# A change to a kernel

A Trainium2 kernel in raw Bass. Each change is traced through the code before it is run; then its result is given, and at the end why.

## The inputs

From the reference program:

~~~python
kernel_name = 'mk_gnn_resnorm_d4_gnn_r32_032b86'
~~~

The reference program's inputs, by name, type and shape:

~~~text
x: float32 [3125, 32]
src: int32 [100000]
dst: int32 [100000]
edge_attr_3: float32 [100000, 3]
edge_attr_32: float32 [100000, 32]
edge_attr_4: float32 [100000, 4]
edge_attr_5: float32 [100000, 5]
edge_weight: float32 [100000]
edge_weight1: float32 [100000, 1]
L1_gnn_W: float32 [6, 8, 8]
L2_gnn_W1: float32 [32, 64]
L2_gnn_b1: float32 [64]
L2_gnn_W2: float32 [64, 256]
L2_gnn_b2: float32 [256]
L2_gnn_si_w0: float32 [8, 8]
L2_gnn_si_w1: float32 [8, 8]
L3_gnn_Wq: float32 [32, 32]
L3_gnn_Wk: float32 [32, 32]
L3_gnn_Wv: float32 [32, 32]
L3_gnn_Wo: float32 [32, 32]
~~~

## The kernel

This version passes the check below. Parts that the changes do not touch are left out, as marked.

~~~python
from contextlib import ExitStack
import math
import numpy as np
import concourse.bass as bass
from concourse import mybir
F32 = mybir.dt.float32
I32 = mybir.dt.int32
BF16 = mybir.dt.bfloat16
ALU = mybir.AluOpType
ACT = mybir.ActivationFunctionType
AX = mybir.AxisListType
N, E, D = 3125, 100000, 32
P = 125
TE = E // P
T = 20
B = 2 * T
ITERS = TE // B
L = 128
H = -(-N // L)
NPAD = L * H
# ... lines 21 to 23 left out
HEADS, DH = 4, 8
HID = 64
GW = 15 * M
# ... lines 27 to 30 left out
A, C, S = 7, 4, 3
Q = 4
LOOK = [2, 1, 0, 2]
# ... lines 34 to 39 stand in the diff
    def __init__(self, eng, sem):
        self.eng, self.sem, self.count, self.loop = eng, sem, 0, None
    def step(self, inst):
        inst.then_inc(self.sem, 1)
        self.count += 1
    def settle(self):
        if self.loop:
            i, per, first, _ = self.loop
            self.eng.wait_ge(self.sem, (i - first) * per + self.count)
        else:
            self.eng.wait_ge(self.sem, self.count)
    def enter(self, i, per, first=0):
        self.loop = (i, per, first, self.count)
    def leave(self, iters):
        _, per, _, base = self.loop
        assert self.count - base == per, (self.count - base, per)
        self.count, self.loop = base + iters * per, None
def gnn_kernel(nc, x, src, dst, ea3, ea32, ea4, ea5, ew, ew1, w_tp, w_mlp1, b_mlp1, w_mlp2,
               b_mlp2, si0, si1, wq, wk, wv, wo, out):
    ctx = ExitStack()
    with ctx:
        def sb(name, shape, dt=F32):
            return ctx.enter_context(nc.sbuf_tensor(name, shape, dt))
        def sem(name):
            return ctx.enter_context(nc.semaphore(name))
# ... lines 65 to 74 left out
        bounds = dram("bounds", (1, NPAD + 1))
        big = sb("big", [128, 25600])
# ... lines 77 to 93 left out
        at += Q * P
        sh5_flat = big[:, at:at + TE * 5]
        sh5 = sh5_flat.rearrange("p (t c) -> p t c", c=5)
        at += TE * 5
# ... lines 98 to 105 stand in the diff
        quad = big[:, 0:9 * TE].rearrange("p (t c) -> p t c", c=9)
        xT = big[:, 0:NPAD]
        vals = big[:, :].rearrange("p (t c) -> p t c", c=D)
        xg = sb("xg", [128, B * GW])
# ... lines 110 to 116 left out
        squares = xg[:, 3800:3800 + H * D].rearrange("p (h c) -> p h c", h=H)
        ends = xg[:, 0:H * RW]
        si_s = xg[:, 1280:1280 + H * D].rearrange("p (h c) -> p h c", h=H)
        fwd = xg[:, 0:HEADS * TE].rearrange("p (h t) -> p h t", h=HEADS)
# ... lines 121 to 128 stand in the diff
        msg = work[:, 0:B * D].rearrange("p (t c) -> p t c", c=D)
        tmp = work[:, B * D:B * D + T * 24].rearrange("p (t c) -> p t c", c=24)
        tmp2 = work[:, B * D + T * 24:B * D + 2 * T * 24].rearrange("p (t c) -> p t c", c=24)
        shx = work[:, B * D + 2 * T * 24:B * D + 2 * T * 24 + 4 * T].rearrange("p (t c) -> p t c", c=4)
# ... lines 133 to 138 stand in the diff
        sh3 = sh3_flat.rearrange("p (t c) -> p t c", c=3)
        table = sb("table", [128, A, Q * P], F16)
        parts = sb("parts", [128, A, S, C * D], BF16)
        rc_f = sb("rc", [128, 2 * 2 * Q * P])
        rc = [rc_f[:, s_ * 1000:(s_ + 1) * 1000].bitcast(F16).rearrange("p (a e) -> p a e", a=2) for s_ in range(2)]
# ... lines 144 to 149 left out
        cval = sb("cval", [128, 3])
        spill = sb("spill", [128, NPAD])
        keep = sb("keep", [128, TE])
        neg = sb("neg", [128, TE + 1])
        dst_i = neg[:, 0:TE].bitcast(I32)
        idx = [sb(f"idx{s}", [128, T], I32) for s in range(2)]
        carry = sb("carry", [128, RW])
        before = sb("before", [128, 8], I32)
# ... lines 158 to 160 left out
        has = sb("has", [128, H])
        end_c = sb("end_c", [128, H])
        start_c = sb("start_c", [128, H])
        end_i = sb("end_i", [128, H], I32)
        start_i = sb("start_i", [128, H], I32)
        tot = sb("tot", [128, H])
        hist = sb("hist", [128, H])
        cum = sb("cum", [128, H])
        dots = sb("dots", [128, T, M])
        inits = sb("inits", [128, 2 * HEADS])
# ... lines 171 to 178 stand in the diff
        ident = sb("ident", [128, 128])
        last_l = sb("last_l", [128, 128])
        wmix = sb("wmix", [D, GW])
        w1blk = sb("w1blk", [128, Q, 128])
# ... lines 183 to 190 left out
        bank = [ctx.enter_context(nc.psum_tensor(f"bank{i}", [128, 512], F32)) for i in range(8)]
# ... lines 192 to 196 left out
        s_ew = sem("edge_weight_loaded")
# ... lines 198 to 206 left out
        s_hidx = sem("end_rows_ready")
        s_begun = sem("gathers_begun")
        s_acc = sem("sums_ready")
# ... lines 210 to 216 stand in the diff
        v_done = sem("vector_done")
        s_tail = sem("vector_to_tensor")
        s_tback = sem("tensor_to_vector")
        s_bnd = sem("bounds_written")
        s_bld = sem("bounds_loaded")
        s_gidx = sem("node_indices_ready")
# ... lines 223 to 258 left out
        s_lk = sem("candidates_summed")
        s_mk = sem("candidates_masked")
        s_lp = sem("rows_turned")
        s_lc = sem("looked_up_rows_copied")
# ... lines 263 to 267 left out
        WBANKS = [0, 1, 2, 7]
        TQ = T // 4
        PAIRS = T // 2
        def rep(ap, dims):
            return ap.unsqueeze(len(ap.shape)).broadcast_to(dims)
        RC0 = [0, 16 * ITERS, 0, 2 * 16 * ITERS]
        wlist = [(wmix[0:M, 0:M], w_tp[0, :, :]), (wmix[0:M, 7 * M:8 * M], w_tp[2, :, :])]
        for c, first, comps in ((1, 1, (0, 1, 2)), (3, 4, (0, 1, 2)), (4, 8, (1, 2, 0, 1)), (5, 12, (0, 1, 2))):
# ... lines 276 to 291 left out
        def _(sp):
            dst2 = dst.rearrange("(p t) -> p t", p=P)
            src2 = src.rearrange("(p t) -> p t", p=P)
            sums_v = sums.rearrange("(p t) c -> p t c", p=P)
# ... lines 296 to 302 stand in the diff
            sp.wait_ge(s_prev0, 1)
            sp.dma_start(before[1:P, 0:1], dst2[0:P - 1, TE - 1:TE], allow_slow_non_contiguous=True).then_inc(s_prev, 16)
            sp.dma_start(before[0:P, 1:2], dst2[:, 0:1], allow_slow_non_contiguous=True).then_inc(s_prev, 16)
            def node_rows(l):
                if l == 1:
                    sp.wait_ge(s_pc, NG)
                    sp.dma_start(node_g.rearrange("(h l) c -> l h c", l=L), nodeout).then_inc(s_nw, 16)
                elif l == 2:
                    sp.wait_ge(s_xn, 2)
                    sp.dma_start(node_x.rearrange("(h l) c -> l h c", l=L), xn[:, :, :]).then_inc(s_nw, 16)
                else:
                    sp.wait_ge(s_pc, 3 * NG)
                    sp.dma_start(node_kv.rearrange("(h l) c -> l h c", l=L), kvout).then_inc(s_nw, 16)
                    sp.dma_start(node_q.rearrange("(h l) c -> l h c", l=L), qout).then_inc(s_nw, 16)
            for l in range(4):
# ... lines 318 to 329 left out
                def rc_in(i, s):
                    n = Q * LOOK[l] * P
                    if not isinstance(i, int):
                        sp.wait_ge(s_mk, i * (2 * LOOK[l]) + (LOOKED[l] + (s - 1) * LOOK[l]))
                    sp.dma_start(rc[s][:, :, 0:n],
# ... lines 335 to 340 stand in the diff
                        if l == 0 and s == 1 and isinstance(i, int):
                            sp.wait_ge(s_rcc, 16)
# ... lines 343 to 349 stand in the diff
                                sp.wait_ge(s_eft[s], i)
                            sp.dma_start(ef[0:P, s, :], ef_v[:, bass.ds((i * B + s * T) * D, T * D)]).then_inc(s_ef[s], 16)
                        if l == 3 and s == 0:
                            if not isinstance(i, int):
                                sp.wait_ge(s_qu, i)
                            sp.dma_start(qs[0:P, :, :].rearrange("p t c -> p (t c)"),
                                         qs_v[:, bass.ds(i * (B * D), B * D)]).then_inc(s_ql, 16)
                def sums_out(i):
                    sp.wait_ge(s_acc, i + (l * ITERS + 1))
                    sp.dma_start(sums_v[:, bass.ds(i * B, B), :], acc[0:P, :, :]).then_inc(s_sum, 16)
                loads(0)
                with sp.Fori(1, ITERS) as i:
                    loads(i)
                    if l < 3:
# ... lines 364 to 377 stand in the diff
                for s in range(2):
                    sp.wait_ge(s_acc3[s], i + 1)
                    sp.dma_start(sums3_v[:, bass.ds((i * 2 + s) * EB, EB), :], accs[s][0:P, :, :]).then_inc(s_sum3[s], 16)
            sp.wait_ge(s_xn, 4)
            sp.dma_start(out[0:L * HF, :].rearrange("(h l) c -> l h c", l=L), xn[:, 0:HF, :]).then_inc(s_out, 16)
            sp.dma_start(out[L * HF:N, :], xn[0:REST, HF, :]).then_inc(s_out, 16)
            sp.wait_ge(s_out, 32)
        @block.gpsimd
        def _(pool):
            pool.iota(iota_i[:, :], [[1, L]], base=0, channel_multiplier=0).then_inc(s_iota, 1)
            pool.iota(before[:, 2:3], [[0, 1]], base=TE, channel_multiplier=TE).then_inc(s_iota, 1)
            pool.iota(start_i[:, :], [[L, H]], base=DUMP, channel_multiplier=1).then_inc(s_iota, 1)
# ... lines 390 to 405 left out
            for l in range(4):
                if l:
                    pool.wait_ge(s_nw, (16, 32, 64)[l - 1])
                if l == 3:
                    pool.indirect_dma_start(qcarry[0:P, :], None, node_q,
                                            bass.IndirectOffsetOnAxis(ap=before[0:P, 1:2], axis=0)).then_inc(s_qg, 16)
                    pool.wait_ge(s_qz, 16 * ZERO_DMAS)
                    for h in range(H):
# ... lines 414 to 420 stand in the diff
                        if l == 3:
                            pool.wait_ge(s_val[s], i + 1)
                        pool.sem_inc(s_begun, 1)
                        for t in range(GATHERED[l]):
# ... lines 425 to 430 stand in the diff
                    pool.wait_ge(s_sum, (l + 1) * ITERS * 16)
                else:
                    for s in range(2):
                        pool.wait_ge(s_sum3[s], TE // EB // 2 * 16)
                w = SWID[l]
                for h in range(H):
                    pool.indirect_dma_start(ends[:, h * w:(h + 1) * w], None, sums if l < 3 else sums3,
                                            bass.IndirectOffsetOnAxis(ap=end_i[:, h:h + 1], axis=0)).then_inc(s_end, 16)
        @block.vector
        def _(vec):
# ... lines 441 to 477 left out
            def split(l):
# ... lines 479 to 485 left out
                for k in range(S):
# ... lines 487 to 490 left out
                    if k < S - 1:
                        for hs, a, c0, c1 in views:
                            from_ = (xn[:, hs, :] if k == 0 else rest[:, hs, :]).rearrange("p (c a) f -> p c a f", a=a)
                            ch.step(vec.tensor_tensor(rest[:, hs, :].rearrange("p (c a) f -> p c a f", a=a), from_,
# ... lines 495 to 541 stand in the diff
                    vec.wait_ge(s_sum, i * 16 + l * (ITERS * 16))
                for f in range(D):
                    ch.step(vec.tensor_tensor_scan(acc[0:P, :, f], keep[0:P, bass.ds(i * B, B)], msg[0:P, :, f],
                                                   carry[0:P, f:f + 1], ALU.mult, ALU.add))
                ch.settle()
                vec.tensor_copy(carry[0:P, 0:D], acc[0:P, B - 1, :]).then_inc(s_acc, 1)
                vec.wait_ge(s_acc, i + (l * ITERS + 1))
            def looked_up(l, s, i):
                vec.wait_ge(s_lc, i * (2 * LOOK[l]) + (LOOKED[l] + (s + 1) * LOOK[l]))
            def gathered(l, s, i):
# ... lines 552 to 613 stand in the diff
                ch.step(vec.tensor_scalar(wmix[:, M:8 * M], wmix[:, M:8 * M], 1 / math.sqrt(3), None, ALU.mult))
                ch.step(vec.tensor_scalar(wmix[:, 8 * M:12 * M], wmix[:, 8 * M:12 * M], 1 / math.sqrt(6), None, ALU.mult))
                for n, c in ((0, alpha), (1, alpha), (2, alpha / math.sqrt(3)), (3, alpha)):
                    ch.step(vec.tensor_scalar(w2v[:, :, n * M:(n + 1) * M], w2v[:, :, n * M:(n + 1) * M], c, None, ALU.mult))
# ... lines 618 to 624 stand in the diff
                vec.wait_ge(s_end, (l + 1) * H * 16)
                ch.step(vec.tensor_tensor(rows, rows, rep(has[:, :], [L, H, w]), ALU.mult))
# ... lines 627 to 667 left out
            def mixed(i, last):
                for s in range(2):
                    col = i * B + s * T
                    here = slice(s * T, (s + 1) * T)
                    r, m = rows1[0:P, here, :], msg[0:P, here, :]
                    sh = sh3[0:P, bass.ds(col, T), :]
                    ta, tb = tmp[0:P, :, :], tmp2[0:P, :, :]
# ... lines 675 to 682 stand in the diff
                                              rep(sh, [P, T, 3, M]), ALU.mult))
                    ch.settle()
                    ch.step(vec.tensor_reduce(dots[0:P, :, :], ta.rearrange("p t (k o) -> p t o k", k=3), AX.X, ALU.add))
                    ch.step(vec.tensor_tensor(m[:, :, M:D], m[:, :, M:D], tb, ALU.add))
# ... lines 687 to 695 left out
                    for j in range(3):
# ... lines 697 to 705 left out
                        ch.step(vec.tensor_tensor(m[:, :, M:D], m[:, :, M:D], t_, ALU.add))
# ... lines 707 to 713 stand in the diff
                                          xn[:, :, M:D].rearrange("p h (o k) -> p h k o", k=3),
                                          rows[:, :, M:D].rearrange("p h (k o) -> p h k o", k=3), ALU.add))
# ... lines 716 to 720 left out
            def weighed(i, last):
                for s in range(2):
                    col = i * B + s * T
# ... lines 724 to 741 left out
                    vec.tensor_tensor(pr[:, :, :, 5 * M:6 * M], w[:, :, :, 3 * M:4 * M],
                                      rep(v[:, :, :, 2], [P, T, M, M]), ALU.mult).then_inc(s_use[2][s], 1)
# ... lines 744 to 751 left out
                    ch.step(vec.tensor_tensor(m[:, :, 0:M], m[:, :, 0:M], rd[:, :, 2 * M:3 * M], ALU.add))
                    ch.step(vec.tensor_tensor(m[:, :, M:D], m[:, :, M:D], tmp2[0:P, :, :], ALU.add))
# ... lines 754 to 760 stand in the diff
            vec.wait_ge(s_pc, 2 * NG)
            ch.step(vec.tensor_tensor(xn[:, :, :], xn[:, :, :], si_s[:, :, :], ALU.add))
# ... lines 763 to 769 left out
            def scored(i, last):
# ... lines 771 to 777 left out
                ch.step(vec.memset(beforef[:, 3:4], 0.0))
# ... lines 779 to 785 stand in the diff
                    ch.settle()
                    vec.tensor_reduce(sc[0:P, :, bass.ds(i * B + s * T, T)].rearrange("p h t -> p t h"),
# ... lines 788 to 795 stand in the diff
                for h in range(HEADS):
                    ch.step(vec.tensor_tensor_scan(fwd[0:P, h, :], neg[0:P, 0:TE], sc[0:P, h, :],
                                                   first_f(h), ALU.add, ALU.max))
                    ch.step(vec.tensor_tensor_scan(bwd[0:P, h, ::-1], neg[0:P, TE:0:-1], sc[0:P, h, ::-1],
                                                   first_b(h), ALU.add, ALU.max))
            for s in range(2):
                vec.wait_ge(s_val[s], ITERS + 1)
# ... lines 803 to 873 left out
        def _(pe):
            def spilled(l):
                w, cols = SWID[l], SCOL[l]
                if l < 3:
                    pe.wait_ge(s_acc, (l + 1) * ITERS)
                    state = carry[0:P, 0:D]
                else:
                    pe.wait_ge(s_acc3[1], TE // EB // 2)
                    state = accs[1][0:P, EB - 1, :]
                for h in range(H):
                    n, c = (0, h) if h < cols else (1, h - cols)
# ... lines 885 to 930 stand in the diff
                    if g < NG:
                        if g >= 2:
                            pe.wait_ge(s_tc, call * NG + g - 1)
                        for k in range(min(4, H - 4 * g)):
                            last = pe.transpose(bank[3 + g % 2][0:D, k * L:(k + 1) * L], rows[:, 4 * g + k, :], ident[:, :])
                        last.then_inc(s_tp, 1)
                    if g:
# ... lines 938 to 941 left out
                        for k in range(min(4, H - 4 * j)):
                            h = 4 * j + k
                            last = pe.matmul(bank[5 + j % 2][:, k * w:(k + 1) * w], xT[0:D, h * L:(h + 1) * L], weights,
                                             start=True, stop=True)
                        last.then_inc(s_pj, 1)
            pe.wait_ge(s_const, 2)
            pe.wait_ge(s_rcf, 1)
            for b in range(8):
                if b >= 2:
                    pe.wait_ge(s_rcc, 2 * (b - 1))
# ... lines 952 to 969 stand in the diff
            pe.wait_ge(s_xn, 1)
# ... lines 971 to 978 left out
            with pe.Fori(0, ITERS) as i:
                for s in range(2):
                    pe.wait_ge(s_ef[s], i * 16 + 16)
                    for g in range(TQ):
                        place = bank[3][:, g * P:(g + 1) * P] if g < 4 else bank[4][:, 0:P]
                        last = pe.transpose(place, ef[0:P, s, g * 4 * D:(g + 1) * 4 * D], ident[0:P, 0:P])
# ... lines 985 to 990 left out
                    for k in range(Q):
                        last = pe.matmul(bank[3][:, k * P:(k + 1) * P], w1blk[:, k, :], efT[:, 4 * P:5 * P], start=True, stop=True)
                    last.then_inc(s_hp, 1)
                    pe.wait_ge(s_hc, i * 10 + (5 * s + 5))
                    for j in range(PAIRS):
                        if j >= 4:
                            pe.wait_ge(s_wc, i * (2 * PAIRS) + (s * PAIRS + j - 3))
                        for r in range(2):
                            g, k = divmod(2 * j + r, Q)
                            h_ = hid[:, k, g * P:(g + 1) * P] if g < 4 else hid_last[:, k, :]
                            last = pe.matmul(bank[WBANKS[(s * PAIRS + j) % 4]][0:P, r * 256:(r + 1) * 256], h_, w2[:, :],
# ... lines 1002 to 1008 left out
            pe.wait_ge(s_tail, 3)
            for k in range(4):
                last = pe.transpose(bank[0][0:HEADS, k * 128:k * 128 + P], packed[0:P, k, :], ident[0:P, 0:P])
            last.then_inc(s_tback, 1)
            pe.wait_ge(s_tail, 4)
            pe.transpose(bank[0][0:P, 0:HEADS], fT[:, 4, 0:P], ident[0:HEADS, 0:HEADS])
            pe.transpose(bank[0][0:P, HEADS:2 * HEADS], fT[:, 6, 0:P], ident[0:HEADS, 0:HEADS]).then_inc(s_tback, 1)
            spilled(3)
            pe.wait_ge(s_attn, 1)
# ... lines 1018 to 1023 stand in the diff
            act.dma_start(sh5_flat[0:P, :], ea5.rearrange("(p t) c -> p (t c)", p=P)).then_inc(s_attr, 16)
            for b in range(8):
                act.wait_ge(s_rct, 2 * b + 2)
                for a in range(2):
                    act.copy(turned[0:100, b, a, :], bank[5 + b % 2][0:100, a * 128:a * 128 + P]).then_inc(s_rcc, 1)
            act.wait_ge(s_wclr, 7)
            act.dma_start(xn[:, 0:HF, :], x[0:L * HF, :].rearrange("(h l) c -> l h c", l=L)).then_inc(s_x, 16)
            act.dma_start(xn[0:REST, HF, :], x[L * HF:N, :]).then_inc(s_x, 16)
# ... lines 1032 to 1037 left out
            def copies(l, i, s):
                for g in range(LOOK[l]):
                    w = stacks[l].shape[1]
                    n = i * (2 * LOOK[l]) + (LOOKED[l] + s * LOOK[l] + g)
                    t = s * T + GATHERED[l] + g * Q
                    act.wait_ge(s_use[l][s], i + 1)
                    act.wait_ge(s_lp, n + 1)
                    act.copy([rows0, rows1, None, rows3][l][0:P, t:t + Q, :],
                             bank[5 + (s * LOOK[l] + g) % 2][0:P, 0:Q * w].rearrange("p (t c) -> p t c", c=w)).then_inc(s_lc, 1)
# ... lines 1047 to 1049 left out
            def evacuate(call):
                w = PROJ[call]
                for g in range(NG + 1):
                    if g < NG:
                        n = min(4, H - 4 * g)
                        act.wait_ge(s_tp, call * NG + g + 1)
                        act.copy(xT[0:D, 4 * g * L:(4 * g + n) * L], bank[3 + g % 2][0:D, 0:n * L]).then_inc(s_tc, 1)
                    if g:
# ... lines 1058 to 1064 left out
                        elif call == 2:
                            act.copy(kvout[:, hs, :], got[:, :, 0:KV])
# ... lines 1067 to 1073 stand in the diff
            for c in range(C):
# ... lines 1075 to 1136 left out
~~~

## The check

Each version is built for the chip and then run in the instruction-level simulator with its race detector on. The run must end, and the outputs must be finite and agree with the reference within bounds. A version can fail by a data race, a semaphore race, a deadlock, NaN or inf, wrong values, a read of memory that it has not written, or a refusal by the build. The simulator fills memory that was never written with NaN and refuses most reads of bytes that still belong to an earlier tile.

## Change 1, to the kernel above

~~~diff
--- before.py
+++ after.py
@@ -34,6 +34,8 @@
 LOOKED = [2 * ITERS * sum(LOOK[:l]) for l in range(5)]
 GATHERED = [T - Q * g for g in LOOK]
 F16 = mybir.dt.float16
+K = 32
+NB, TB = E // K, TE // K
 BIG = 1e30
 DUMP = E
 class Chain:
@@ -98,8 +100,11 @@
         zero = big[:, at:at + 800]
         at += 800
         assert at <= 25600
-        lo_le = big[:, 0:T * L // 2].bitcast(BF16).rearrange("p (t c) -> p t c", c=L)
-        hi_eq = big[:, 1280:1280 + T * H // 2].bitcast(BF16).rearrange("p (t c) -> p t c", c=H)
+        lo_le = big[:, 0:TB * L // 2].bitcast(BF16).rearrange("p (t c) -> p t c", c=L)
+        hi_eq = big[:, 1600:1600 + TB * H // 2 + 1].bitcast(BF16)[:, 0:TB * H].rearrange("p (t c) -> p t c", c=H)
+        next_b = big[:, 6400:6400 + NPAD]
+        block_i = big[:, 9600:9600 + H * K].bitcast(I32).rearrange("p (h k) -> p h k", k=K)
+        block_f = big[:, 10400:10400 + H * K].rearrange("p (h k) -> p h k", k=K)
         src_f = big[:, 2000:2000 + 3 * TE].rearrange("p (a t) -> p a t", a=3)
         src_i = big[:, 4400:4400 + TE].bitcast(I32)
         turned = big[:, 5200:5200 + 8 * P].bitcast(F16).rearrange("p (b a e) -> p b a e", b=8, a=2)
@@ -121,8 +126,12 @@
         acc2 = sb("acc2", [128, 2 * EB * RW])
         acc = acc2[:, 0:B * D].rearrange("p (t c) -> p t c", c=D)
         accs = [acc2[:, s * EB * RW:(s + 1) * EB * RW].rearrange("p (t c) -> p t c", c=RW) for s in range(2)]
-        onehot = acc2[:, 1280:1280 + A * 250].bitcast(BF16).rearrange("p (a e) -> p a e", a=A)
-        masked = acc2[:, 3040:3540]
+        OHW = A * Q * P // 2
+        def as_onehot(ap):
+            return ap.bitcast(BF16).rearrange("p (a e) -> p a e", a=A)
+        onehot0, masked0 = as_onehot(acc2[:, 1280:1280 + OHW]), acc2[:, 3040:3540]
+        onehots_of = [[onehot0, as_onehot(xg[:, 2560:2560 + OHW])], [onehot0, as_onehot(big[:, 7200:7200 + OHW])], None,
+                      [onehot0, as_onehot(xg[:, 2560:2560 + OHW])]]
         hid = acc2[:, 1280:1280 + 16 * P].rearrange("p (k n) -> p k n", k=Q)
         bwd = acc2[:, 0:HEADS * TE].rearrange("p (h t) -> p h t", h=HEADS)
         work = sb("work", [128, 2 * B * D])
@@ -133,6 +142,7 @@
         rest = work[:, B * D:B * D + H * D].rearrange("p (h c) -> p h c", h=H)
         qs = work[:, 0:B * D].rearrange("p (t c) -> p t c", c=D)
         qe = work[:, B * D:2 * B * D].rearrange("p (t c) -> p t c", c=D)
+        masked_of = [[masked0, xg[:, 1280:1780]], [masked0, big[:, 9000:9500]], None, [masked0, acc2[:, 0:500]]]
         sc_flat = sb("sc", [128, HEADS * TE])
         sc = sc_flat[:, :].rearrange("p (h t) -> p h t", h=HEADS)
         sh3_flat = sc_flat[:, 0:TE * 3]
@@ -171,8 +181,8 @@
         packed = sb("packed", [128, 4, HEADS])
         stretch = sb("stretch", [128, 1])
         brow = sb("brow", [H, L])
-        hilo = sb("hilo", [128, 2, T], I32)
-        hilof = sb("hilof", [128, 2, T])
+        hilo = sb("hilo", [128, 2, TB], I32)
+        hilof = sb("hilof", [128, 2, TB])
         iota_l = sb("iota_l", [128, L])
         iota_i = big[:, 6200:6200 + L].bitcast(I32)
         edge_end = sb("edge_end", [128, 2])
@@ -210,7 +220,9 @@
         s_sum = sem("sums_written")
         s_acc3 = [sem(f"sums3_ready_{s}") for s in range(2)]
         s_sum3 = [sem(f"sums3_written_{s}") for s in range(2)]
-        s_onehot = sem("onehots_ready")
+        s_onehot = sem("block_onehots_ready")
+        s_bidx = sem("block_indices_ready")
+        s_blk = sem("blocks_gathered")
         s_hist = sem("histogram_ready")
         s_zero = sem("zero_ready")
         s_qz = sem("qstart_cleared")
@@ -296,7 +308,6 @@
             sums3_v = sums3.rearrange("(p t) c -> p t c", p=P)
             ef_v = ea32.rearrange("(p t) c -> p (t c)", p=P)
             qs_v = qstart[0:E, :].rearrange("(p t) c -> p (t c)", p=P)
-            bounds_hl = [bounds[0:1, k:k + NPAD].rearrange("a (h l) -> (a h) l", l=L) for k in range(2)]
             sp.dma_start(dst_i[0:P, :], dst2).then_inc(s_dst, 16)
             sp.dma_start(src_i[0:P, :], src2).then_inc(s_src, 16)
             sp.dma_start(ew_s[0:P, :], ew.rearrange("(p t) -> p t", p=P)).then_inc(s_ew, 16)
@@ -335,6 +346,8 @@
                                  rcrow[:, bass.ds((i * B + s * T + GATHERED[l]) * P, n)].partition_broadcast(128)).then_inc(s_rc[s], 16)
                 def loads(i):
                     for s in range(2):
+                        if LOOK[l] and not isinstance(i, int):
+                            rc_in(i, s)
                         if not isinstance(i, int):
                             sp.wait_ge(s_gat[l][s], i * (16 * GATHERED[l]))
                         sp.dma_start(idx[s][0:P, :], src2[:, bass.ds(i * B + s * T, T)]).then_inc(s_idx[l][s], 16)
@@ -343,7 +356,7 @@
                             rc_out()
                             for k in range(2):
                                 rc_in(0, k)
-                        elif LOOK[l] and (l or not isinstance(i, int)):
+                        elif LOOK[l] and l and isinstance(i, int):
                             rc_in(i, s)
                         if l == 2:
                             if not isinstance(i, int):
@@ -364,14 +377,6 @@
                         sums_out(i - 1)
                 if l < 3:
                     sums_out(ITERS - 1)
-                if l == 0:
-                    sp.wait_ge(s_tail, 2)
-                    sp.dma_start(bounds_hl[1], brow[:, :]).then_inc(s_bnd, 16)
-                    sp.dma_start(bounds[0:1, 0:1], zero[0:1, 0:1]).then_inc(s_bnd, 16)
-                    sp.wait_ge(s_bnd, 32)
-                    sp.dma_start(brow[:, :], bounds_hl[0]).then_inc(s_bld, 16)
-                    sp.dma_start(spill[0:P, :], bounds[0:1, 0:NPAD].broadcast_to([P, NPAD])).then_inc(s_bld, 16)
-                    sp.dma_start(xg[0:P, 0:NPAD], bounds[0:1, 1:NPAD + 1].broadcast_to([P, NPAD])).then_inc(s_bld, 16)
                 if l < 3:
                     node_rows(l + 1)
             with sp.Fori(0, TE // EB // 2) as i:
@@ -414,7 +419,7 @@
                         pool.indirect_dma_start(qstart, bass.IndirectOffsetOnAxis(ap=start_i[:, h:h + 1], axis=0),
                                                 qout[:, h, :], None).then_inc(s_qw, 16)
                     pool.wait_ge(s_qw, 16 * H)
-                with pool.Fori(0, ITERS) as i:
+                def gathers(i):
                     for s in range(2):
                         pool.wait_ge(s_idx[l][s], i * 16 + 16)
                         pool.wait_ge(s_use[l][s], i + 1)
@@ -425,6 +430,14 @@
                             pool.indirect_dma_start(slots[l][0:P, s * T + t, :], None, tables[l],
                                                     bass.IndirectOffsetOnAxis(ap=idx[s][0:P, t:t + 1], axis=0)
                                                     ).then_inc(s_gat[l][s], 16)
+                if l == 0:
+                    gathers(0)
+                    pool.wait_ge(s_bidx, 1)
+                    for h in range(H):
+                        pool.indirect_dma_start(block_i[:, h, :], None, dst.rearrange("(b k) -> b k", k=K),
+                                                bass.IndirectOffsetOnAxis(ap=end_i[:, h:h + 1], axis=0)).then_inc(s_blk, 16)
+                with pool.Fori(1 if l == 0 else 0, ITERS) as i:
+                    gathers(i)
                 if l == 0:
                     pool.wait_ge(s_gidx, 1)
                 if l < 3:
@@ -495,47 +508,47 @@
                                                       at_(k, a, c0, c1), ALU.subtract))
                         ch.settle()
                 vec.memset(beforef[:, 3:4], 0.0).then_inc(s_parts, 1)
+            def group(l, i, s, g):
+                return i * (2 * LOOK[l]) + (LOOKED[l] + s * LOOK[l] + g), (s * LOOK[l] + g) % 2
             def onehots(l, i, s, g):
+                n, slot = group(l, i, s, g)
                 if g == 0:
                     vec.wait_ge(s_rc[s], RC0[l] + i * 16 + 16)
-                n = i * (2 * LOOK[l]) + (LOOKED[l] + s * LOOK[l] + g)
-                if not isinstance(n, int) or n:
-                    vec.wait_ge(s_lk, n)
+                if not isinstance(n, int) or n > 1:
+                    vec.wait_ge(s_lk, n - 1)
                 for a, b in ((0, 4), (4, A)):
-                    vec.tensor_tensor(onehot[:, a:b, :], rc[s][:, 0, g * Q * P:(g + 1) * Q * P].unsqueeze(1).broadcast_to([128, b - a, Q * P]),
+                    vec.tensor_tensor(onehots_of[l][slot][:, a:b, :],
+                                      rc[s][:, 0, g * Q * P:(g + 1) * Q * P].unsqueeze(1).broadcast_to([128, b - a, Q * P]),
                                       table[:, a:b, :], ALU.is_equal).then_inc(s_oh, 1)
             def mask(l, i, s, g):
-                n = i * (2 * LOOK[l]) + (LOOKED[l] + s * LOOK[l] + g)
+                n, slot = group(l, i, s, g)
                 vec.wait_ge(s_lk, n + 1)
-                if not isinstance(n, int) or n:
-                    vec.wait_ge(s_lp, n)
-                vec.scalar_tensor_tensor(masked[:, :], rc[s][:, 1, g * Q * P:(g + 1) * Q * P], cval[:, 1:2],
-                                         bank[3][:, 0:Q * P], ALU.is_equal, ALU.mult).then_inc(s_mk, 1)
+                if not isinstance(n, int) or n > 1:
+                    vec.wait_ge(s_lp, n - 1)
+                vec.scalar_tensor_tensor(masked_of[l][slot], rc[s][:, 1, g * Q * P:(g + 1) * Q * P], cval[:, 1:2],
+                                         bank[3 + slot][:, 0:Q * P], ALU.is_equal, ALU.mult).then_inc(s_mk, 1)
             def ahead(l, i, s, stage, last):
                 if LOOK[l] == 0 or (last and s == 1):
                     return
-                i, s = (i, 1) if s == 0 else (i + 1, 0)
-                if stage == 0:
-                    onehots(l, i, s, 0)
-                elif stage == 1:
-                    mask(l, i, s, 0)
-                    if LOOK[l] == 2:
-                        onehots(l, i, s, 1)
-                elif LOOK[l] == 2:
-                    mask(l, i, s, 1)
+                if stage < 2 * LOOK[l]:
+                    g = stage // 2
+                    if stage % 2 == 0:
+                        mask(l, *((i, 1) if s == 0 else (i + 1, 0)), g)
+                    elif not last:
+                        onehots(l, i + 1, s, g)
             def first_lookups(l):
-                for g in range(LOOK[l]):
-                    onehots(l, 0, 0, g)
-                    mask(l, 0, 0, g)
-            def bodies(l, body, per):
-                first = 0
-                if l == 0:
-                    body(0, False)
-                    first = 1
-                with vec.Fori(first, ITERS - 1) as i:
-                    ch.enter(i, per, first)
+                groups = [(0, s, g) for s in range(2) for g in range(LOOK[l])]
+                for k in range(2):
+                    onehots(l, *groups[k]) if k < len(groups) else None
+                for k in range(LOOK[l]):
+                    mask(l, *groups[k])
+                    if k + 2 < len(groups):
+                        onehots(l, *groups[k + 2])
+            def bodies(body, per):
+                with vec.Fori(0, ITERS - 1) as i:
+                    ch.enter(i, per)
                     body(i, False)
-                ch.leave(ITERS - 1 - first)
+                ch.leave(ITERS - 1)
                 body(ITERS - 1, True)
             def scans(i, l):
                 if l or not isinstance(i, int) or i:
@@ -552,62 +565,73 @@
                 vec.wait_ge(s_gat[l][s], (i + 1) * (16 * GATHERED[l]))
                 if LOOK[l]:
                     looked_up(l, s, i)
-            vec.wait_ge(s_ew, 16)
+            ch.step(vec.tensor_scalar(hilo[0:P, 0, :], dst_i[0:P, K - 1::K], 7, None, ALU.arith_shift_right))
+            ch.step(vec.tensor_scalar(hilo[0:P, 1, :], dst_i[0:P, K - 1::K], L - 1, None, ALU.bitwise_and))
+            ch.settle()
+            ch.step(vec.tensor_copy(hilof[0:P, :, :], hilo[0:P, :, :]))
+            ch.settle()
+            ch.step(vec.tensor_tensor(hi_eq[0:P, :, :], iota_l[0:P, 0:H].unsqueeze(1).broadcast_to([P, TB, H]),
+                                      rep(hilof[0:P, 0, :], [P, TB, H]), ALU.is_equal))
+            vec.tensor_tensor(lo_le[0:P, :, :], iota_l[0:P, :].unsqueeze(1).broadcast_to([P, TB, L]),
+                              rep(hilof[0:P, 1, :], [P, TB, L]), ALU.is_ge).then_inc(s_onehot, 1)
             vec.wait_ge(s_x, 32)
             split(0)
+            vec.wait_ge(s_hist, 1)
+            ch.step(vec.tensor_copy(hist[:, :], bank[0][:, 0:H]))
+            vec.tensor_copy(tot[:, :], bank[0][:, 0:H]).then_inc(s_tail, 1)
+            vec.wait_ge(s_tback, 1)
+            ch.step(vec.tensor_copy(end_c[:, :], bank[0][:, 64:64 + H]))
+            ch.settle()
+            ch.step(vec.tensor_tensor_scan(cum[:, :], end_c[:, :], zero[:, 0:H], 0.0, ALU.add, ALU.add))
+            ch.settle()
+            ch.step(vec.tensor_tensor(hist[:, 1:H], hist[:, 1:H], cum[:, 0:H - 1], ALU.add))
+            ch.settle()
+            ch.step(vec.tensor_scalar(hist[:, :], hist[:, :], float(NB - 1), None, ALU.min))
+            ch.settle()
+            vec.tensor_copy(end_i[:, :], hist[:, :]).then_inc(s_bidx, 1)
+            vec.wait_ge(s_ew, 16)
             first_lookups(0)
             def weighted(i, last):
                 for s in range(2):
                     col = i * B + s * T
                     here = slice(s * T, (s + 1) * T)
                     ahead(0, i, s, 0, last)
-                    ch.step(vec.tensor_scalar(hilo[0:P, 0, :], dst_i[0:P, bass.ds(col, T)], 7, None, ALU.arith_shift_right))
-                    ch.step(vec.tensor_scalar(hilo[0:P, 1, :], dst_i[0:P, bass.ds(col, T)], L - 1, None, ALU.bitwise_and))
-                    ch.settle()
-                    ch.step(vec.tensor_copy(hilof[0:P, :, :], hilo[0:P, :, :]))
-                    ch.settle()
-                    ch.step(vec.tensor_tensor(hi_eq[0:P, :, :], iota_l[0:P, 0:H].unsqueeze(1).broadcast_to([P, T, H]),
-                                              rep(hilof[0:P, 0, :], [P, T, H]), ALU.is_equal))
-                    vec.tensor_tensor(lo_le[0:P, :, :], iota_l[0:P, :].unsqueeze(1).broadcast_to([P, T, L]),
-                                      rep(hilof[0:P, 1, :], [P, T, L]), ALU.is_ge).then_inc(s_onehot, 1)
-                    looked_up(0, s, i)
-                    ahead(0, i, s, 1, last)
                     gathered(0, s, i)
                     vec.tensor_tensor(msg[0:P, here, :], rows0[0:P, here, :],
                                       rep(ew_s[0:P, bass.ds(col, T)], [P, T, D]), ALU.mult).then_inc(s_use[0][s], 1)
-                    vec.wait_ge(s_hist, i * 2 + s + 1)
-                    ch.step(vec.tensor_tensor(hist[:, :], hist[:, :], bank[0][:, 0:H], ALU.add))
-                    ahead(0, i, s, 2, last)
+                    for stage in (1, 2, 3):
+                        ahead(0, i, s, stage, last)
                 for s in range(2):
                     vec.wait_ge(s_use[0][s], i + 2)
                 scans(i, 0)
-            bodies(0, weighted, 2 * 5 + D)
-            ch.settle()
-            vec.tensor_copy(tot[:, :], hist[:, :]).then_inc(s_tail, 1)
-            vec.wait_ge(s_tback, 1)
-            ch.step(vec.tensor_copy(tot[:, :], bank[0][:, 64:64 + H]))
-            ch.settle()
-            ch.step(vec.tensor_tensor_scan(cum[:, :], tot[:, :], zero[:, 0:H], 0.0, ALU.add, ALU.add))
-            ch.step(vec.tensor_copy(end_c[:, 0:1], hist[:, 0:1]))
-            ch.settle()
-            vec.tensor_tensor(end_c[:, 1:H], hist[:, 1:H], cum[:, 0:H - 1], ALU.add).then_inc(s_hidx, 1)
-            vec.wait_ge(s_tback, 2)
-            vec.tensor_copy(brow[:, :], bank[0][0:H, 128:256]).then_inc(s_tail, 1)
-            vec.wait_ge(s_tback, 3)
-            ch.step(vec.tensor_copy(cum[:, :], bank[0][:, 256:256 + H]))
-            vec.wait_ge(s_bld, 48)
-            ch.settle()
-            ch.step(vec.tensor_tensor(has[:, :], end_c[:, :], cum[:, :], ALU.is_gt))
-            ch.step(vec.tensor_scalar(tot[:, :], end_c[:, :], -1.0, 0.0, ALU.add, ALU.max))
-            ch.step(vec.tensor_tensor(cum[:, :], cum[:, :], start_c[:, :], ALU.subtract))
-            ch.step(vec.tensor_scalar(spill[0:P, :], spill[0:P, :], edge_end[0:P, 0:1], None, ALU.is_lt))
-            ch.settle()
-            ch.step(vec.tensor_copy(end_i[:, :], tot[:, :]))
-            ch.step(vec.tensor_tensor(cum[:, :], cum[:, :], has[:, :], ALU.mult))
-            ch.step(vec.scalar_tensor_tensor(spill[0:P, :], xg[0:P, 0:NPAD], edge_end[0:P, 0:1], spill[0:P, :],
-                                             ALU.is_gt, ALU.mult))
-            ch.settle()
-            vec.tensor_tensor(start_i[:, :], cum[:, :], start_c[:, :], ALU.add).then_inc(s_gidx, 1)
+            def bounds_out():
+                ch.step(vec.tensor_scalar(cum[:, :], start_c[:, :], -float(DUMP), None, ALU.add))
+                vec.wait_ge(s_blk, 16 * H)
+                ch.step(vec.tensor_copy(block_f, block_i))
+                ch.settle()
+                ch.step(vec.tensor_tensor(block_f, block_f, rep(cum[:, :], [L, H, K]), ALU.is_le))
+                ch.settle()
+                ch.step(vec.tensor_reduce(tot[:, :], block_f, AX.X, ALU.add))
+                ch.settle()
+                vec.scalar_tensor_tensor(end_c[:, :], hist[:, :], float(K), tot[:, :], ALU.mult, ALU.add).then_inc(s_hidx, 1)
+                vec.wait_ge(s_tback, 2)
+                vec.tensor_copy(brow[:, :], bank[0][0:H, 128:256]).then_inc(s_tail, 1)
+            def bounds_in():
+                vec.wait_ge(s_tback, 3)
+                ch.step(vec.tensor_copy(cum[:, :], bank[0][:, 256:256 + H]))
+                vec.wait_ge(s_bld, 48)
+                ch.settle()
+                ch.step(vec.tensor_tensor(has[:, :], end_c[:, :], cum[:, :], ALU.is_gt))
+                ch.step(vec.tensor_scalar(tot[:, :], end_c[:, :], -1.0, 0.0, ALU.add, ALU.max))
+                ch.step(vec.tensor_tensor(cum[:, :], cum[:, :], start_c[:, :], ALU.subtract))
+                ch.step(vec.tensor_scalar(spill[0:P, :], spill[0:P, :], edge_end[0:P, 0:1], None, ALU.is_lt))
+                ch.settle()
+                ch.step(vec.tensor_copy(end_i[:, :], tot[:, :]))
+                ch.step(vec.tensor_tensor(cum[:, :], cum[:, :], has[:, :], ALU.mult))
+                ch.step(vec.scalar_tensor_tensor(spill[0:P, :], next_b[0:P, :], edge_end[0:P, 0:1], spill[0:P, :],
+                                                 ALU.is_gt, ALU.mult))
+                ch.settle()
+                vec.tensor_tensor(start_i[:, :], cum[:, :], start_c[:, :], ALU.add).then_inc(s_gidx, 1)
             def weights():
                 alpha = 0.25
                 vec.wait_ge(s_wts, 16 * len(wlist))
@@ -618,7 +642,15 @@
                 ch.step(vec.tensor_scalar(wsi[:, :], wsi[:, :], 1 / math.sqrt(M), None, ALU.mult))
                 ch.settle()
                 vec.tensor_scalar(wkvq[:, 2 * D:3 * D], wkvq[:, 2 * D:3 * D], 1 / math.sqrt(DH), None, ALU.mult).then_inc(s_scaled, 1)
+            weighted(0, False)
+            bounds_out()
+            with vec.Fori(1, ITERS - 1) as i:
+                ch.enter(i, D, 1)
+                weighted(i, False)
+            ch.leave(ITERS - 2)
+            bounds_in()
             weights()
+            weighted(ITERS - 1, True)
             def summed(l):
                 w, cols = SWID[l], SCOL[l]
                 rows = ends[:, 0:H * w].rearrange("p (h c) -> p h c", h=H)
@@ -675,8 +707,8 @@
                     ch.settle()
                     ch.step(vec.tensor_copy(shx[0:P, :, 0:2], sh[:, :, 1:3]))
                     ch.step(vec.tensor_copy(shx[0:P, :, 2:4], sh[:, :, 0:2]))
+                    ahead(1, i, s, 0, last)
                     gathered(1, s, i)
-                    ahead(1, i, s, 0, last)
                     ch.step(vec.tensor_tensor(m, r[:, :, 0:4 * M], rep(ew1_s[0:P, bass.ds(col, T)], [P, T, D]), ALU.mult))
                     ch.step(vec.tensor_tensor(by3(ta), by3(r[:, :, 4 * M:7 * M]), rep(sh, [P, T, 3, M]), ALU.mult))
                     ch.step(vec.tensor_tensor(by3(tb), r[:, :, 7 * M:8 * M].unsqueeze(2).broadcast_to([P, T, 3, M]),
@@ -707,7 +739,7 @@
                 ch.settle()
                 scans(i, 1)
             first_lookups(1)
-            bodies(1, mixed, 2 * 17 + D)
+            bodies(mixed, 2 * 17 + D)
             def add_swapped(rows):
                 ch.step(vec.tensor_tensor(xn[:, :, 0:M], xn[:, :, 0:M], rows[:, :, 0:M], ALU.add))
                 ch.step(vec.tensor_tensor(xn[:, :, M:D].rearrange("p h (o k) -> p h k o", k=3),
@@ -754,7 +786,7 @@
                 ch.settle()
                 scans(i, 2)
             first_lookups(2)
-            bodies(2, weighed, 2 * 12 + D)
+            bodies(weighed, 2 * 12 + D)
             rows = summed(2)
             add_swapped(rows)
             ch.settle()
@@ -779,7 +811,6 @@
                 for s in range(2):
                     here = slice(s * T, (s + 1) * T)
                     ahead(3, i, s, 0, last)
-                    looked_up(3, s, i)
                     gathered(3, s, i)
                     ch.step(vec.tensor_tensor(rows3[0:P, here, 0:D], rows3[0:P, here, 0:D], qe[0:P, here, :], ALU.mult))
                     ahead(3, i, s, 1, last)
@@ -788,8 +819,9 @@
                                       rows3[0:P, here, 0:D].rearrange("p t (h d) -> p t h d", h=HEADS),
                                       AX.X, ALU.add).then_inc(s_use[3][s], 1)
                     ahead(3, i, s, 2, last)
+                    ahead(3, i, s, 3, last)
             first_lookups(3)
-            bodies(3, scored, D + 1 + 2)
+            bodies(scored, D + 1 + 2)
             for s in range(2):
                 vec.wait_ge(s_use[3][s], ITERS + 1)
             def maxima(first_f, first_b):
@@ -885,46 +917,38 @@
                     last = pe.matmul(bank[1 + n][:, c * w:(c + 1) * w], spill[0:P, h * L:(h + 1) * L], state,
                                      start=True, stop=True)
                 last.then_inc(s_spill, 1)
-            def candidates(l, i, s, g):
-                n = i * (2 * LOOK[l]) + (LOOKED[l] + s * LOOK[l] + g)
+            def candidates(l, n, slot):
                 for half, (a0, a1) in enumerate(((0, 4), (4, A))):
                     pe.wait_ge(s_oh, n * 2 + half + 1)
                     for a in range(a0, a1):
                         for k in range(S):
-                            last = pe.matmul(bank[3][:, 0:Q * P], parts[:, a, k, :], onehot[:, a, :],
+                            last = pe.matmul(bank[3 + slot][:, 0:Q * P], parts[:, a, k, :], onehots_of[l][slot][:, a, :],
                                              start=(a == 0 and k == 0), stop=(a == A - 1 and k == S - 1))
                 last.then_inc(s_lk, 1)
-            def turned_rows(l, i, s, g):
-                n = i * (2 * LOOK[l]) + (LOOKED[l] + s * LOOK[l] + g)
+            def turned_rows(l, n, slot):
                 pe.wait_ge(s_mk, n + 1)
+                if not isinstance(n, int) or n > 1:
+                    pe.wait_ge(s_lc, n - 1)
                 w = stacks[l].shape[1]
                 for j in range(Q):
-                    last = pe.matmul(bank[5 + (s * LOOK[l] + g) % 2][0:P, j * w:(j + 1) * w], masked[:, j * P:(j + 1) * P],
+                    last = pe.matmul(bank[5 + slot][0:P, j * w:(j + 1) * w], masked_of[l][slot][:, j * P:(j + 1) * P],
                                      stacks[l][:, :], start=True, stop=True)
                 last.then_inc(s_lp, 1)
-            def lookups(l):
+            def lookups(l, between=None):
+                per = 2 * LOOK[l]
                 pe.wait_ge(s_parts, (1, 2, 0, 3)[l])
-                if l:
-                    with pe.Fori(0, ITERS) as i:
-                        for s in range(2):
-                            for g in range(LOOK[l]):
-                                candidates(l, i, s, g)
-                                turned_rows(l, i, s, g)
-                    return
-                for g in range(LOOK[0]):
-                    candidates(0, 0, 0, g)
-                    turned_rows(0, 0, 0, g)
-                def step(i, s, i1, s1):
-                    candidates(0, i1, s1, 0)
-                    count(i, s)
-                    turned_rows(0, i1, s1, 0)
-                    candidates(0, i1, s1, 1)
-                    turned_rows(0, i1, s1, 1)
-                with pe.Fori(0, ITERS - 1) as i:
-                    step(i, 0, i, 1)
-                    step(i, 1, i + 1, 0)
-                step(ITERS - 1, 0, ITERS - 1, 1)
-                count(ITERS - 1, 1)
+                candidates(l, LOOKED[l], 0)
+                def body(i, last=False):
+                    for j in range(per):
+                        if not (last and j == per - 1):
+                            candidates(l, i * per + (LOOKED[l] + j + 1), (j + 1) % 2)
+                        turned_rows(l, i * per + (LOOKED[l] + j), j % 2)
+                if between:
+                    body(0)
+                    between()
+                with pe.Fori(1 if between else 0, ITERS - 1) as i:
+                    body(i)
+                body(ITERS - 1, True)
             def project(call, rows, weights):
                 w = PROJ[call]
                 for g in range(NG + 1):
@@ -952,18 +976,18 @@
                 for a in range(2):
                     pe.transpose(bank[5 + b % 2][0:100, a * 128:a * 128 + P], src_f[0:P, 1 + a, b * 100:(b + 1) * 100],
                                  ident[0:P, 0:P]).then_inc(s_rct, 1)
-            def count(i, s):
-                pe.wait_ge(s_onehot, i * 2 + s + 1)
-                for t in range(T):
-                    last = pe.matmul(bank[0][:, 0:H], lo_le[0:P, t, :], hi_eq[0:P, t, :], start=(t == 0), stop=(t == T - 1))
-                last.then_inc(s_hist, 1)
-            lookups(0)
+            pe.wait_ge(s_onehot, 1)
+            for t in range(TB):
+                last = pe.matmul(bank[0][:, 0:H], lo_le[0:P, t, :], hi_eq[0:P, t, :], start=(t == 0), stop=(t == TB - 1))
+            last.then_inc(s_hist, 1)
             pe.wait_ge(s_tail, 1)
             pe.matmul(bank[0][:, 64:64 + H], last_l[:, :], tot[:, :], start=True, stop=True).then_inc(s_tback, 1)
-            pe.wait_ge(s_hidx, 1)
-            pe.transpose(bank[0][0:H, 128:256], end_c[:, :], ident[:, :]).then_inc(s_tback, 1)
-            pe.wait_ge(s_bld, 48)
-            pe.transpose(bank[0][:, 256:256 + H], brow[:, :], ident[0:H, 0:H]).then_inc(s_tback, 1)
+            def turned_bounds():
+                pe.wait_ge(s_hidx, 1)
+                pe.transpose(bank[0][0:H, 128:256], end_c[:, :], ident[:, :]).then_inc(s_tback, 1)
+                pe.wait_ge(s_bld, 48)
+                pe.transpose(bank[0][:, 256:256 + H], brow[:, :], ident[0:H, 0:H]).then_inc(s_tback, 1)
+            lookups(0, turned_bounds)
             pe.wait_ge(s_gidx, 1)
             spilled(0)
             pe.wait_ge(s_scaled, 1)
@@ -1018,6 +1042,7 @@
             project(3, si_s, wos[:, :])
         @block.scalar
         def _(act):
+            bounds_hl = [bounds[0:1, k:k + NPAD].rearrange("a (h l) -> (a h) l", l=L) for k in range(2)]
             act.dma_start(ew1_s[0:P, :], ew1.rearrange("(p t) c -> p (t c)", p=P)).then_inc(s_attr, 16)
             act.dma_start(sh3_flat[0:P, :], ea3.rearrange("(p t) c -> p (t c)", p=P)).then_inc(s_attr, 16)
             act.dma_start(sh4_flat[0:P, :], ea4.rearrange("(p t) c -> p (t c)", p=P)).then_inc(s_attr, 16)
@@ -1067,7 +1092,18 @@
                             act.copy(qout[:, hs, :], got[:, :, KV:3 * D]).then_inc(s_pc, 1)
                         else:
                             act.copy(si_s[:, hs, :], got).then_inc(s_pc, 1)
-            with act.Fori(0, ITERS) as i:
+            for s in range(2):
+                copies(0, 0, s)
+            copies(0, 1, 0)
+            act.wait_ge(s_tail, 2)
+            act.dma_start(bounds_hl[1], brow[:, :]).then_inc(s_bnd, 16)
+            act.dma_start(bounds[0:1, 0:1], zero[0:1, 0:1]).then_inc(s_bnd, 16)
+            act.wait_ge(s_bnd, 32)
+            act.dma_start(brow[:, :], bounds_hl[0]).then_inc(s_bld, 16)
+            act.dma_start(spill[0:P, :], bounds[0:1, 0:NPAD].broadcast_to([P, NPAD])).then_inc(s_bld, 16)
+            act.dma_start(next_b[0:P, :], bounds[0:1, 1:NPAD + 1].broadcast_to([P, NPAD])).then_inc(s_bld, 16)
+            copies(0, 1, 1)
+            with act.Fori(2, ITERS) as i:
                 for s in range(2):
                     copies(0, i, s)
             act.wait_ge(s_scaled, 1)
~~~

### Trace

1. The hunks, in order.
   - Constants: K=32, NB=3125, TB=25 (TE=800, H=25, L=128, ITERS=20, T=20).
   - `big`: `lo_le` 0:1600, `hi_eq` from 1600 (313 words), new `next_b` 6400:9600, `block_i` 9600:10400, `block_f` 10400:11200.
   - `onehots_of`/`masked_of`: two slots per layer, over acc2, xg and big. `hilo`/`hilof` grow to TB.
   - Semaphores: `s_onehot` renamed, `s_bidx` and `s_blk` new.
   - SP: bounds DMAs removed, `rc_in` moved to the head of `loads`.
   - GpSimd: `gathers(0)`, then 25 block gathers, then the loop.
   - Vector: two-slot `onehots`/`mask`, new `ahead`, `first_lookups`, `bodies`; a block histogram up front; `bounds_out`/`bounds_in` around the l=0 loop.
   - Tensor: two-slot `candidates`/`turned_rows`, `lookups(l, between)`, one histogram, `turned_bounds`.
   - Scalar: bounds DMAs placed among the `copies` of layer 0.

2. Histogram arithmetic. `dst_i[0:P, K-1::K]` gives 800/32 = 25 columns, the last destination of each block. 25 matmuls into bank 0 count blocks by high part, with low part at most l. After the `last_l` matmul and the scan, `hist` is the number of blocks whose last destination is at most the node. It is clamped to 3124 and becomes the gather index. `end_c = 32*hist + count(dst <= node)`. A node past all edges gives 32*3124+32 = 100000. The values are right for sorted destinations.

3. Views. `hi_eq` takes 626 bf16 and keeps 625, ending at word 1913, below `src_f` at 2000. `iota_i` ends at 6328, below `next_b`. Is `zero` ready for the earlier scan, and is 6400:11200 free of other early users? The deciding lines (77 to 93, 441 to 477) are left out, so this stays open.

4. `end_i` and the gathers. GpSimd reads `end_i` after `s_bidx`. Vector rewrites it in `bounds_in`, which comes after `vec.wait_ge(s_blk, 16 * H)` in `bounds_out`. The 25 gathers share one semaphore, but the wait is for their full total, 400. That total closes the question.

5. `rc_in` counts with LOOK=2. s=0 waits `s_mk` ≥ 4i-2 and s=1 waits 4i. Buffer rc[s] was last read by groups up to 4(i-1)+2s+1, so 4i-2+2s masks suffice: 4i-2 and 4i. They match.

6. Slot reuse. `onehots` for group n waits `s_lk` ≥ n-1, so candidates n-2 are done. `mask` n waits `s_lp` ≥ n-1, and `turned_rows` n waits `s_lc` ≥ n-1. Does candidates n overwrite bank 3+slot before mask n-2 has read it? Candidates n waits for onehots n, and Vector issues that after mask n-2 (`first_lookups`: onehots 0, 1, mask 0, onehots 2, mask 1, onehots 3). The Trainium skill's PSUM page gives Vector's queue as strict FIFO, so the read comes first.

7. Chain counts. `weighted` steps the chain only in `scans`, D times, and `ch.enter(i, D, 1)` with `ch.leave(ITERS - 2)` fits trips 1 to 18.

8. First trip of layer 0 on Tensor. `lookups(0, turned_bounds)` runs candidates 0. Then `body(0)`, with per = 4, runs candidates 1, turned 0, candidates 2, turned 1, candidates 3, turned 2, candidates 4, turned 3. `between()` is next, and only then `Fori(1, 19)`. When `between()` starts, `s_lk` = 5 and `s_lp` = 4 at most. Its first line is `pe.wait_ge(s_hidx, 1)`.

9. First trip on Vector. `first_lookups(0)` does onehots 0 to 3 and masks 0 and 1; Tensor supplies candidates 0 and 1 meanwhile. `weighted(0, False)`, s=0, proceeds as follows:
   - Stage 0 is mask 2; it needs `s_lk` 3, which arrives. `gathered` needs `s_lc` 2, which arrives from turned 0 and 1.
   - Stage 1 is onehots 4, needing rc[0] for i=1 (mk ≥ 2, met).
   - Stage 2 is mask 3 and stage 3 is onehots 5.

   s=1 then follows:
   - Stage 0 is mask(1,0,0), group 4, needing `s_lk` 5. It is met by candidates 4.
   - `gathered` needs `s_lc` 4, met by turned 3.
   - Stage 1 is onehots 6.
   - Stage 2 is `mask(l, i + 1, 0, 1)`, group 4+0+1 = 5: `vec.wait_ge(s_lk, n + 1)` is a wait for 6.

10. Who raises `s_lk` to 6? Only candidates 5, the first act of `body(1)`, which stands behind `between()`. Tensor there waits for `s_hidx` 1. The printed increment is the last line of `bounds_out`, and Vector calls `bounds_out()` only after `weighted(0, False)` returns. Could `ahead` skip the mask? It returns early only for LOOK 0 or for `last and s == 1`. Here LOOK[0]=2, last is False and stage 2 < 4, so it does not. Vector waits for Tensor and Tensor for Vector: a cycle on every schedule.

11. Scalar shows a second cycle. It runs `copies(0, 0, 0)`, `copies(0, 0, 1)`, then `copies(0, 1, 0)`, groups 4 and 5, waiting for `s_lp` 5 and 6. Turned 4 is in `body(1)`, after `turned_bounds`. The second half of that routine waits for `s_bld` 48, whose DMAs Scalar issues only after `copies(0, 1, 0)`. Even with `s_hidx` given, Tensor and Scalar would hold each other.

12. Remaining places. For layers 1 and 3 `between` is None, and each body runs one group of candidates ahead. Vector's onehots run two groups ahead and its masks wait only for candidates that need no later Vector work. No cycle is found there. The xg slots of layer 0 (1280:1780, 2560:4310) lie inside 4800 words. What else occupies big 7200:9500 in layer 1 is in left-out lines.

13. Weighing. The cycle of step 10 is certain and comes in the first trip of layer 0, before any output. The cycle of step 11 is equally certain behind it. The open points of step 3 are only possible faults. The forecast is that the kernel hangs, with Vector at `s_lk` ≥ 6 and Tensor at `s_hidx` ≥ 1.

Verdict before the run: it deadlocks (chance of passing: 3 in 100).

### Result

The version deadlocked.

~~~text
DeadlockException: Deadlock detected!
simulate(): machine quiescent with 10 timeline(s) still parked — deadlock:
  Core 0: PE waits for DVE, DVE waits for PE.
  The program has branches, so an instruction said to be still to come may never run.
  Core 0: PE is stuck at I-3591 (Matmult, kernel.py:987): end_rows_ready (Sem137) is 0 and must be >= 1. DVE I-1525 (TensorScalarPtr, kernel.py:616) would add 1, but comes 42 instructions after I-1475, where DVE is stuck.
  Core 0: DVE is stuck at I-1475 (EventSemaphore, just before kernel.py:528): candidates_summed (Sem196) is 5 and must be >= 6. PE I-3631 (Matmult, kernel.py:925) would add 1, but comes 26 instructions after I-3591, where PE is stuck; 18 more instructions would add to it.
  Core 0: ACT is stuck at I-4921 (TensorCopy, kernel.py:1070): rows_turned (Sem198) is 4 and must be >= 5. PE I-3639 (Matmult, kernel.py:934) would add 1, but comes 31 instructions after I-3591, where PE is stuck; 19 more instructions would add to it.
  Core 0: PL is stuck at I-537 (RegisterAlu, just before kernel.py:430): idx_loaded_0_0 (Sem111) is 32 and must be >= 48. SP I-104 (DMACopy, kernel.py:353) adds 16 on each pass of its loop, and SP is stuck in that loop at I-5370.
  Core 0: SP is stuck at I-5370 (FusedRegOps, just before kernel.py:372): sums_r
~~~

## Trying a fix

Steps 10 and 11: PE at `end_rows_ready` 0, DVE at `candidates_summed` 5 of 6, ACT at `rows_turned` 4 of 5. `between()` must follow `turned_rows` 5 yet precede `turned_rows` 6, whose mask follows `bounds_out()`; hence the middle of trip 1. The SP line is cut.

~~~diff
--- before.py
+++ after.py
@@ -939,13 +939,15 @@
                 pe.wait_ge(s_parts, (1, 2, 0, 3)[l])
                 candidates(l, LOOKED[l], 0)
-                def body(i, last=False):
+                def body(i, last=False, midway=None):
                     for j in range(per):
                         if not (last and j == per - 1):
                             candidates(l, i * per + (LOOKED[l] + j + 1), (j + 1) % 2)
                         turned_rows(l, i * per + (LOOKED[l] + j), j % 2)
+                        if midway and j == LOOK[l] - 1:
+                            midway()
                 if between:
                     body(0)
-                    between()
-                with pe.Fori(1 if between else 0, ITERS - 1) as i:
+                    body(1, midway=between)
+                with pe.Fori(2 if between else 0, ITERS - 1) as i:
                     body(i)
                 body(ITERS - 1, True)
~~~

Tensor now runs candidates 5 and 6 and turned rows 4 and 5 before `s_hidx`. Their onehots and masks all lie in `weighted(0, False)`, so Vector reaches `bounds_out()`, and Scalar finishes `copies(0, 1, 0)` and issues the bounds DMAs. The loop then starts at 2, as Scalar's does, and every group is still handled once. The remaining risk is a second fault that the hang hid, above all an overlap in `big`, whose other views are left out. Chance of passing: 84 in 100.

The patched version passed the check.

The run confirms that moving `between()` into trip 1 lets the kernel end with right values; the patched version was not run on a chip. The patch cures both cycles and gives up no part of the change, since Scalar's order stands. Candidates 6 need not precede `turned_bounds`: `mask` 6 comes after `bounds_out()`. The forecast risk in `big` did not show; it rested on left-out views. No other place had to be mended to pass the check.

## Why change 1 failed

The rule comes from the code: two waits are dead when the increment that each needs comes, in the other engine's order, after the other wait. Before the change, Vector, Tensor and SP each reached the bounds work only after their layer 0 loops, and SP issued the bounds DMAs, so no lookup of layer 0 stood behind them. The Trainium skill's page on hangs lists unsatisfiable semaphore waits as a cause, so a chip would hang too (not run).

The trace in hindsight. The forecast was right. Step 10 decided it, with the counts of steps 8 and 9. Step 11's second cycle is real in the code; in the patched version turned groups 4 and 5 come before `turned_bounds`, so Scalar's order could stay.

Step 10 is false in one detail: the increment of `s_hidx` is not on the last line of `bounds_out`, because `vec.wait_ge(s_tback, 2)` and the copy to `brow` follow it. The cycle does not depend on that.

Step 12 is too broad in one detail: "Vector's onehots run two groups ahead" holds for layer 3. In layer 1, where LOOK is 1, `first_lookups` issues onehots 0, 1 and mask 0 and stops, so onehots lead the masks by one. Its conclusion of no cycle agrees with the passing run.

Step 1 is too broad in two details: layer 2 has no slots, its entry being `None`, and `rc_in` moves to the head of `loads` only for the looped trips, since trip 0 of layers 1 and 3 keeps its place. Neither bears on the cycle.

Step 3 and the end of step 12 rested on left-out lines. The patched version keeps those `big` ranges and passes the check.

To carry over. When a one-off stage is inserted into a software-pipelined engine loop, count how many groups the engine that feeds the stage needs before it can raise the stage's semaphore, and check that those groups are issued ahead of the stage's wait. Do the same for any third engine whose DMAs the stage awaits.
